# A change to a kernel

A Trainium2 kernel in raw Bass. Each change is traced through the code before it is run; then its result is given, and at the end why.

## The inputs

From the reference program:

~~~python
kernel_name = 'mk_seq_preln_d1_jaxref_r4_826e3a'
_drawn_inputs = setup_inputs
def setup_inputs(seed: int=0):
    np.random.seed(seed)
    _w = jnp.asarray
    def _L0_attn_setup():
        import jax, jax.numpy as jnp
        import numpy as np
        import math
        B, N, E, D = (4, 2048, 256, 64)
        key = jax.random.key(seed)
        kx, kq, kk, kv, ko = jax.random.split(key, 5)
        x = jax.random.normal(kx, (B, N, E), dtype=jnp.float32)
        wq = jnp.sign(jax.random.normal(kq, (D, E), dtype=jnp.float32)) / math.sqrt(E)
        wk = jnp.sign(jax.random.normal(kk, (D, E), dtype=jnp.float32)) / math.sqrt(E)
        wv = jnp.sign(jax.random.normal(kv, (D, E), dtype=jnp.float32)) / math.sqrt(E)
        wo = jnp.sign(jax.random.normal(ko, (E, D), dtype=jnp.float32)) / math.sqrt(D)
        return {'x': x, 'wq': wq, 'wk': wk, 'wv': wv, 'wo': wo}
    _L0_attn_in = _L0_attn_setup()
    def _L0_ffn_setup():
        import jax, jax.numpy as jnp
        import numpy as np
        import math
        BETA = 0.9
        THRESHOLD = 1.0
        NUM_STEPS = 5
        ALPHA = 2.0
        @jax.custom_vjp
        def spike_fn(u):
            return (u > 0).astype(u.dtype)
        def _spike_fwd(u):
            return (spike_fn(u), u)
        def _spike_bwd(u, g):
            s = jnp.pi / 2.0 * ALPHA * u
            return (g * (ALPHA / 2.0) / (1.0 + s * s),)
        spike_fn.defvjp(_spike_fwd, _spike_bwd)
        key = jax.random.key(seed)
        k1, k2, k3 = jax.random.split(key, 3)
        n_embd = 256
        x = jax.random.normal(k1, (4, 512, n_embd), dtype=jnp.float32)
        W_fc = jax.random.normal(k2, (4 * n_embd, n_embd), dtype=jnp.float32) / math.sqrt(n_embd)
        W_proj = jax.random.normal(k3, (n_embd, 4 * n_embd), dtype=jnp.float32) / math.sqrt(4 * n_embd)
        return {'x': x, 'W_fc': W_fc, 'W_proj': W_proj}
    _L0_ffn_in = _L0_ffn_setup()
    _d = {'L0_attn_x': _L0_attn_in['x'], 'L0_attn_wq': _L0_attn_in['wq'], 'L0_attn_wk': _L0_attn_in['wk'], 'L0_attn_wv': _L0_attn_in['wv'], 'L0_attn_wo': _L0_attn_in['wo'], 'L0_ffn_W_fc': _L0_ffn_in['W_fc'], 'L0_ffn_W_proj': _L0_ffn_in['W_proj']}
    _x0 = _d['L0_attn_x']
    _d['L0_attn_x'] = jax.random.normal(jax.random.fold_in(jax.random.key(seed), 1), (8, 1024, 256), dtype=_x0.dtype)
    del _x0
    return _d
def setup_inputs(seed=0):
    import zlib
    import numpy as np
    out = dict(_drawn_inputs(seed))
    spreads = {}
    factors = {}
    for name, (base, spread) in spreads.items():
        noise = np.random.default_rng([zlib.crc32(name.encode()), seed]).standard_normal(out[name].shape)
        drawn = base * np.exp(spread * noise) if base else spread * noise
        out[name] = jnp.asarray(drawn.astype(out[name].dtype))
    for name, factor in factors.items():
        out[name] = (out[name] * factor).astype(out[name].dtype)
    return out
~~~

## The kernel

This version passes the check below. Parts that the changes do not touch are left out, as marked.

~~~python
import concourse.bass as bass
from concourse import mybir
from contextlib import ExitStack
import math
import numpy as np
BATCHES, SEQ, EMB, HEAD, HID = 8, 1024, 256, 64, 1024
P = 128
GROUP = 512
TILES = GROUP // P
GROUPS = BATCHES * SEQ // GROUP
PER_BATCH = SEQ // GROUP
EC = EMB // P
FC = HID // P
GE = TILES * EMB
RING = 4
EPS = 1e-5
ATT_SCALE = math.sqrt(3.0 / HEAD)
BETA, THRESHOLD, NUM_STEPS = 0.9, 1.0, 5
UNROLL = 4
# ... lines 20 to 22 left out
def spike_counts(y):
    y, one = np.float32(y), np.float32(1.0)
    mem, count = np.float32(0.0), 0
    for _ in range(NUM_STEPS):
        reset = one if mem > np.float32(THRESHOLD) else np.float32(0.0)
        mem = np.float32(np.float32(np.float32(BETA) * mem) + y) - reset * np.float32(THRESHOLD)
        count += int(mem > np.float32(THRESHOLD))
    return count
def spike_thresholds():
    found = []
    for n in range(1, NUM_STEPS + 1):
        low, high = (int(np.float32(v).view(np.int32)) for v in (0.01, 4.0))
        while high - low > 1:
            mid = (low + high) // 2
            if spike_counts(np.int32(mid).view(np.float32)) >= n:
                high = mid
            else:
# ... lines 40 to 50 stand in the diff
            return ctx.enter_context(nc.sbuf_tensor(name, shape, dt))
        def bank(name):
            return ctx.enter_context(nc.psum_tensor(name, [P, 512], f32))
        def sem(name):
            return ctx.enter_context(nc.semaphore(name))
        wkv_raw = sb("wkv_raw", [P, EC * 2 * HEAD])
        wqq_raw = sb("wqq_raw", [P, EC * 2 * HEAD])
        wo2 = sb("wo2", [P, EMB])
        wkv_h, wkv_l = (sb(f"wkv_{s}", [P, EC, 2 * HEAD], f32r) for s in "hl")
        wqq_h, wqq_l = (sb(f"wqq_{s}", [P, EC, 2 * HEAD], f32r) for s in "hl")
# ... lines 61 to 74 stand in the diff
        eo_h, eo_l = (sb(f"eo_{s}", [P, EMB], f32r) for s in "hl")
        relu = sb("relu", [P, 2, GROUP])
        hid = sb("hid", [P, 4, GROUP])
        hid_h, hid_l = (sb(f"hid_{s}", [P, 2, FC, GROUP], f32r) for s in "hl")
        wup_raw = hid[:, :, :].rearrange("p s n -> p (s n)")
        wdn_raw = x1[:, 2:4, :].rearrange("p s n -> p (s n)")
        cnt = sb("cnt", [P, 2, 2, EMB])
        credit = sb("credit", [P, 1 + RING + 2])
# ... lines 83 to 97 stand in the diff
            return {0: work_ps[1], 2: y_ps[1]}.get(n, work_ps[0]) if isinstance(r, int) else work_ps[0]
        def kv_bank(r, n):
# ... lines 100 to 109 stand in the diff
        wdn_high, wdn_ready = sem("wdn_high"), sem("wdn_ready")
        stats_done = [sem(f"stats{n}_done") for n in (1, 2)]
# ... lines 112 to 123 stand in the diff
        att_done, x1_ready = sem("att_done"), sem("x1_ready")
        up_done, relu_done, hid_done = sem("up_done"), sem("relu_done"), sem("hid_done")
        hid_high, hid_ready = sem("hid_high"), sem("hid_ready")
        y_done, count_step, out_ready = sem("y_done"), sem("count_step"), sem("out_ready")
        last_y_done, last_step = sem("last_y_done"), sem("last_step")
        y_free = sem("y_free")
        def counted(r, first, per_round):
            assert first > 0 or isinstance(r, int), first
            return r * per_round + first
        def upto(r, n, per=1, plus=0):
            return counted(r, per * n + plus, per * UNROLL)
        def upto_batches(r, n):
# ... lines 136 to 141 stand in the diff
            with eng.Fori(0, LOOPS) as r:
                for j in range(UNROLL):
                    step(r, FIRST + j)
            for i in range(LAST, GROUPS + 1):
                step(0, i)
        def there(r, n):
            return not isinstance(r, int) or 0 <= n < GROUPS
        def is_first(r, i):
            return isinstance(r, int) and i == 0
        def is_last(r, n):
            return isinstance(r, int) and n == GROUPS - 1
        def lane(r, n, which):
            return 1 if isinstance(r, int) and n == 1 else which
# ... lines 155 to 157 left out
        @block.sync
        def _(sp):
            def load(r, n):
# ... lines 161 to 166 stand in the diff
            def store_last(first, end):
                sp.wait_ge(last_step, end * (NUM_STEPS + 1))
                n, cols = GROUPS - 1, slice(first * EMB, end * EMB)
                sp.dma_start(out_d[n, :, cols], x1[:, n % RING, cols]).then_inc(x1_free[n % RING], 16)
# ... lines 171 to 189 stand in the diff
            with sp.Fori(0, loops) as r:
                for j in range(UNROLL):
                    step(r, FIRST + j)
            for i in range(FIRST + UNROLL * loops, GROUPS):
# ... lines 194 to 197 left out
            for n, s in enumerate(x1_free):
                sp.wait_ge(s, 16 * (GROUPS // RING + 1 + 2 * (n == (GROUPS - 1) % RING)))
# ... lines 200 to 205 stand in the diff
                                    pattern=[[-1, P]], channel_multiplier=1).then_inc(ident_ready, 1)
            pool.wait_ge(half_ready, 1)
# ... lines 208 to 220 stand in the diff
                                        ALU.subtract).then_inc(hid_ready, 1)
# ... lines 222 to 245 stand in the diff
                chunks = slice(h * high.shape[1] // 2, (h + 1) * high.shape[1] // 2)
                nc.scalar.activation(high[:, chunks, :], raw.rearrange("p (k n) -> p k n", k=high.shape[1])[:, chunks, :],
                                     ACT.Copy).then_inc(out_high, 1)
            def rectify(r, i, c):
# ... lines 250 to 252 left out
                nc.scalar.activation(relu[:, c % 2, :], hid_ps[c % 2][:, :], ACT.Relu).then_inc(relu_done, 1)
# ... lines 254 to 258 left out
            def high_half(r, i, c):
                act.wait_ge(hid_done, upto(r, i, FC, c + 1))
                nc.scalar.activation(hid_h[:, i % 2, c, :], hid[:, c % 4, :], ACT.Copy).then_inc(hid_high, 1)
            def kvT_out(r, n):
                act.wait_ge(kvT_done, upto(r, n + 1))
                if there(r, n - 1):
# ... lines 265 to 274 stand in the diff
                act.wait_ge(q_done, upto(r, n + 1))
                if there(r, n - 2):
                    act.wait_ge(att_done, upto(r, n - 1))
                nc.scalar.activation(qT[:, n % 2, :], q_bank(r, n)[:, :], ACT.Copy).then_inc(q_high, 1)
            def energy_first_half(r, n):
# ... lines 280 to 282 left out
                nc.scalar.activation(energy_half[:, :], e_ps[:, 0:HEAD], ACT.Copy, scale=ATT_SCALE)\
                    .then_inc(energy_out, 1)
            def eo_high_half(r, n):
                act.wait_ge(eo_done, upto_batches(r, n + 1))
# ... lines 287 to 301 stand in the diff
                    nc.scalar.activation(x2T_h[:, n % 2, k, :], turn2_banks(r, n)[k][:, :], ACT.Copy).then_inc(x2T_high, 1)
            def first_step():
                for c in range(FC):
                    rectify(0, 0, c)
# ... lines 306 to 320 stand in the diff
                high_half(0, 0, FC - 1)
                kv_high_half(0, 3)
            def step(r, i):
                if is_first(r, i):
                    first_step()
                    return
                for c in range(FC):
# ... lines 328 to 334 left out
                    if there(r, i + 2) and closes_batch(i + 2):
                        if c == 1:
                            energy_first_half(r, i + 2)
# ... lines 338 to 344 stand in the diff
                        x2T_high_half(r, i + 1)
                if there(r, i):
# ... lines 347 to 357 stand in the diff
            kvT_out(0, 1)
            kv_high_half(0, 1)
            half_of_columns(w_loaded["up"], wup_raw, wup_h, wup_high, 1)
            energy_first_half(0, PER_BATCH - 1)
            q_high_half(0, 1)
# ... lines 363 to 368 stand in the diff
        def _(dve):
            def as_f32(half):
                return half.bitcast(f32)
            nc.vector.memset(credit[:, 0:1], 0.0).then_inc(y_free, 2)
            for n, s in enumerate(x1_free):
                nc.vector.memset(credit[:, 1 + n:2 + n], 0.0).then_inc(s, 16)
            def low_half_of_weights(out_high, raw, high, low, ready):
# ... lines 376 to 393 stand in the diff
                    last = nc.vector.bn_stats(stat[b][:, t, :], (xs, x1)[which][:, n % RING, t * EMB:(t + 1) * EMB])
                last.then_inc(stats_done[which], 1)
                dve.wait_ge(stats_done[which], upto(r, n + 1))
                nc.vector.memset(credit[:, 1 + RING + which:2 + RING + which], 0.0)
                for t in range(TILES):
                    last = nc.vector.bn_aggr(mv[b][:, t, :], stat[b][:, t, :])
                last.then_inc(aggregated[which], 1)
# ... lines 401 to 435 stand in the diff
                    last = nc.vector.tensor_tensor(x2T_l[:, n % 2, k, :], turn2_banks(r, n)[k][:, :],
                                                   as_f32(x2T_h[:, n % 2, k, :]), ALU.subtract)
                last.then_inc(x2T_ready, 1)
            def q_low_half(r, n):
                dve.wait_ge(q_high, upto(r, n + 1))
                nc.vector.tensor_tensor(qT[HEAD:P, n % 2, :], q_bank(r, n)[HEAD:P, :],
                                        as_f32(qT[HEAD:P, n % 2, :]), ALU.subtract).then_inc(q_ready, 1)
            def energy_sum(r, n):
# ... lines 444 to 446 left out
                for twice in range(2):
                    last = nc.vector.scalar_tensor_tensor(energy[:, twice, :], e_ps[:, HEAD:P], ATT_SCALE,
                                                          energy_half[:, :], ALU.mult, ALU.add)
                last.then_inc(energy_ready, 1)
# ... lines 451 to 456 left out
            def spikes(r, n, pair, ops):
                for o in ops:
# ... lines 459 to 461 left out
                    cols = slice((2 * pair + a) * EMB, (2 * pair + a + 1) * EMB)
# ... lines 463 to 479 left out
            def last_spikes(t):
                cols = slice(t * EMB, (t + 1) * EMB)
# ... lines 482 to 484 left out
                dve.wait_ge(out_ready, 2 * (GROUPS - 1))
                nc.vector.tensor_scalar(acc, y, THETA[0], None, ALU.is_gt).then_inc(last_step, 1)
                for level in range(1, NUM_STEPS):
                    dve.wait_ge(last_step, t * (NUM_STEPS + 1) + level)
                    nc.vector.scalar_tensor_tensor(acc, y, THETA[level], acc, ALU.is_gt, ALU.add)\
                        .then_inc(last_step, 1)
                dve.wait_ge(last_step, t * (NUM_STEPS + 1) + NUM_STEPS)
                nc.vector.scalar_tensor_tensor(mine, acc, 1.0 / NUM_STEPS, mine, ALU.mult, ALU.add)\
                    .then_inc(last_step, 1)
            def first_moments(r, n):
                if isinstance(r, int) and n == 0:
                    dve.wait_ge(first_pair_loaded, 16)
                else:
# ... lines 498 to 514 stand in the diff
                    first_step()
                    return
                if there(r, i + 3):
                    first_moments(r, i + 3)
                if there(r, i + 2):
# ... lines 520 to 534 stand in the diff
                    return
# ... lines 536 to 568 stand in the diff
        def _(pe):
            mm = nc.tensor.matmul
            pe.wait_ge(ident_ready, 1)
            def three(dst, a, b, start, stop):
                mm(dst, a[0], b[0], start=start, stop=False)
                mm(dst, a[0], b[1], start=False, stop=False)
                return mm(dst, a[1], b[0], start=False, stop=stop)
            def keep_warm(rounds, idle=y_ps[1]):
# ... lines 577 to 615 stand in the diff
                for t in range(TILES):
                    cols = slice(t * P, (t + 1) * P)
                    last = nc.tensor.transpose(kv_bank(r, n)[:, cols], kvT[:, cols], ident[:, :])
# ... lines 619 to 631 stand in the diff
                if not closes_batch(n):
                    if there(r, n - PER_BATCH):
                        pe.wait_ge(eo_ready, upto_batches(r, n))
                for t in range(TILES):
                    flat = [kv[:, t, s, :, :].rearrange("p h d -> p (h d)") for s in range(2)]
                    last = mm(e_ps[:, 0:P], flat[1], flat[0], start=(t == 0 and not closes_batch(n)),
                              stop=(t == TILES - 1 and closes_batch(n)))
                last.then_inc(energy_done, 1)
            def energy_times_wo(r, n):
                pe.wait_ge(energy_ready, upto_batches(r, n + 1))
                if isinstance(r, int) and n == PER_BATCH - 1:
                    pe.wait_ge(w_loaded["o"], 16)
                mm(e_ps[:, 0:EMB], energy[:, :, :].rearrange("p t d -> p (t d)"), wo2[:, :],
                   start=True, stop=True).then_inc(eo_done, 1)
            def attend(r, n):
                pe.wait_ge(eo_ready, upto_batches(r, n + PER_BATCH))
                pe.wait_ge(q_ready, upto(r, n + 2 if there(r, n + 1) and not (isinstance(r, int) and n == 1) else n + 1))
                for t in range(TILES):
# ... lines 650 to 652 left out
                    last = mm(dst, q, eo_l[:, :], start=False, stop=True)
                last.then_inc(att_done, 1)
            def project_up(r, i, c):
                if c == 0:
                    pe.wait_ge(x2T_ready, upto(r, i + 1))
# ... lines 658 to 661 left out
                for k in range(EC):
                    cols = slice(c * P, (c + 1) * P)
                    last = three(hid_ps[c % 2][:, :], (wup_h[:, k, cols], wup_l[:, k, cols]),
                                 (x2T_h[:, i % 2, k, :], x2T_l[:, i % 2, k, :]), k == 0, k == EC - 1)
                last.then_inc(up_done, 1)
            def project_down(r, n, c):
# ... lines 668 to 675 left out
                cols = slice(t * P, (t + 1) * P)
                for f in range(half * FC // 2, (half + 1) * FC // 2):
                    last = three(dst, (hid_h[:, n % 2, f, cols], hid_l[:, n % 2, f, cols]),
                                 (wdn_h[:, f, :], wdn_l[:, f, :]), f == 0, f == FC - 1)
                if c % 4 == 3:
                    last.then_inc(y_done, 1)
            def last_project_down(t, halves):
                cols = slice(t * P, (t + 1) * P)
                for half in halves:
                    pe.wait_ge(hid_ready, (GROUPS - 1) * FC + (half + 1) * FC // 2)
                    for f in range(half * FC // 2, (half + 1) * FC // 2):
                        last = three(last_banks[t][:, 0:EMB], (hid_h[:, (GROUPS - 1) % 2, f, cols],
                                                               hid_l[:, (GROUPS - 1) % 2, f, cols]),
                                     (wdn_h[:, f, :], wdn_l[:, f, :]), f == 0, f == FC - 1)
                if 1 in halves:
                    last.then_inc(last_y_done, 1)
# ... lines 692 to 699 stand in the diff
                        project_kv(0, 2)
                    if c == 3:
# ... lines 702 to 708 stand in the diff
                        turn_second(0, 1)
                    if c == 7:
                        turn_kv(0, 3)
            def step(r, i):
                if is_first(r, i):
# ... lines 714 to 723 left out
                for c in range(FC):
# ... lines 725 to 728 left out
                    if c == 0 and there(r, i + 2):
                        project_q(r, i + 2)
                    if c == 1 and there(r, i + 2):
                        energy_sum(r, i + 2)
                    if c == 2 and there(r, i + 2) and closes_batch(i + 2):
# ... lines 734 to 766 stand in the diff
    from concourse.bass_utils import run_bass_kernel_spmd
    def chunks(w):
        rows, n = w.shape
        return np.ascontiguousarray(w.reshape(rows // P, P, n).transpose(1, 0, 2).reshape(P, -1))
    x, wq, wk, wv, wo, w_fc, w_proj = (np.asarray(a) for a in (
# ... lines 772 to 777 stand in the diff
        "w_up": chunks(w_fc.T),
        "w_down": chunks(w_proj.T),
# ... lines 780 to 783 left out
    out = nc.dram_tensor("out_dram", (BATCHES * SEQ, EMB), mybir.dt.float32, kind="ExternalOutput").ap()
    build(nc, *args, out)
    r = run_bass_kernel_spmd(nc, [{f"{n}_dram": a for n, a in arrays.items()}], core_ids=[0])
    return r.results[0]["out_dram"].reshape(BATCHES, SEQ, EMB)
~~~

## The check

Each version is built for the chip and then run in the instruction-level simulator with its race detector on. The run must end, and the outputs must be finite and agree with the reference within bounds. A version can fail by a data race, a semaphore race, a deadlock, NaN or inf, wrong values, a read of memory that it has not written, or a refusal by the build. The simulator fills memory that was never written with NaN and refuses most reads of bytes that still belong to an earlier tile. The race detector takes semaphore waits and drains, with what follows from them, as order. Queue order serves between TensorE's matmuls and transposes, except in the row-tile case below; on another engine it does not order a compute instruction's write after an earlier compute instruction's read, whatever the distance. It also counts as data races, when nothing orders them, two engines on one PSUM bank and 32-partition quadrant, reads included; two matmuls from different row tiles of one tiling mode into one bank and quadrant; and two Pool instructions in which different Q7 cores both read or both write the same 16 partitions, the cores being counted from each operand's start partition. A wait on an engine's compute instruction covers its earlier compute instructions. Most reads of SBUF or PSUM bytes last written under another tensor's name are refused, padding included.

## Change 1, to the kernel above

~~~diff
--- before.py
+++ after.py
@@ -40,11 +40,12 @@
                 low = mid
         found.append(float(np.int32(low).view(np.float32)))
     return found
-def build(nc, x, w_kv, w_qq, w_o, w_up, w_down, out):
+def build(nc, x, x_turned, w_kv, w_qq, w_o, w_up, w_down, out):
     f32, f32r = mybir.dt.float32, mybir.dt.float32r
     ACT, ALU = mybir.ActivationFunctionType, mybir.AluOpType
     THETA = spike_thresholds()
     x_d = x.rearrange("(g p t) e -> g p (t e)", p=P, t=TILES)
+    xT_d = x_turned.rearrange("(g p) n -> g p n", p=P)
     out_d = out.rearrange("(g p t) e -> g p (t e)", p=P, t=TILES)
     with ExitStack() as ctx:
         def sb(name, shape, dt=f32):
@@ -61,14 +62,16 @@
         wup_h, wup_l = (sb(f"wup_{s}", [P, EC, HID], f32r) for s in "hl")
         wdn_h, wdn_l = (sb(f"wdn_{s}", [P, FC, EMB], f32r) for s in "hl")
         ident = sb("ident", [P, P])
+        averager = sb("averager", [P, P])
         xs = sb("xs", [P, RING, GE])
         x1 = sb("x1", [P, RING, GE])
-        xn = sb("xn", [P, GE])
         x2n = sb("x2n", [P, GE])
-        xnT_h, xnT_l = (sb(f"xnT_{s}", [P, 2, EC, GROUP], f32r) for s in "hl")
+        xT_h, xT_l = (sb(f"xT_{s}", [P, 2, EC, GROUP], f32r) for s in "hl")
         x2T_h, x2T_l = (sb(f"x2T_{s}", [P, 2, EC, GROUP], f32r) for s in "hl")
         qT = sb("qT", [P, 2, GROUP], f32r)
         kvT = sb("kvT", [P, GROUP])
+        kv_scaled = sb("kv_scaled", [P, GROUP])
+        xT_raw = sb("xT_raw", [P, EC, GROUP])
         kv = sb("kv", [P, TILES, 2, 2, HEAD], f32r)
         energy_half = sb("energy_half", [P, HEAD])
         energy = sb("energy", [P, 2, HEAD])
@@ -83,15 +86,18 @@
         stat = [sb(f"stat{n}", [P, TILES, 6]) for n in (1, 2)]
         mv = [sb(f"mv{n}", [P, TILES, 2]) for n in (1, 2)]
         ve = [sb(f"ve{n}", [P, TILES]) for n in (1, 2)]
-        rstd = [sb(f"rstd{n}", [P, TILES]) for n in (1, 2)]
+        rstd1 = sb("rstd1", [P, RING, TILES])
+        rstd2 = sb("rstd2", [P, TILES])
         neg_half = sb("neg_half", [P, TILES])
         hid_ps = [bank(f"hid_ps{n}") for n in range(2)]
         y_ps = [bank(f"y_ps{n}") for n in range(2)]
         work_ps = [bank(f"work_ps{n}") for n in range(2)]
         kv_ps = bank("kv_ps")
         e_ps = bank("e_ps")
-        def turn_banks(r, n):
-            return {1: hid_ps, 2: y_ps}.get(n, work_ps) if isinstance(r, int) else work_ps
+        def turned(r, n):
+            if isinstance(r, int) and n == 1:
+                return x2n[:, :].rearrange("p (k n) -> p k n", k=EC)
+            return xT_raw[:, :, :]
         def turn2_banks(r, n):
             return {0: y_ps}.get(n, work_ps) if isinstance(r, int) else work_ps
         def q_bank(r, n):
@@ -100,10 +106,13 @@
             return {1: y_ps[0]}.get(n, kv_ps) if isinstance(r, int) else kv_ps
         last_banks = work_ps + hid_ps
         first_pair_loaded = sem("first_pair_loaded")
+        xT_loaded = [sem(f"xT_loaded{n}") for n in range(2)]
         x_loaded = [sem(f"x_loaded{n}") for n in range(RING)]
         x1_free = [sem(f"x1_free{n}") for n in range(RING)]
         w_loaded = {n: sem(f"w_loaded_{n}") for n in ("kv", "qq", "o", "up", "down")}
         ident_zero, ident_ready, half_ready = sem("ident_zero"), sem("ident_ready"), sem("half_ready")
+        averager_ready, mean_done = sem("averager_ready"), sem("mean_done")
+        wkv_centred, wqq_centred = sem("wkv_centred"), sem("wqq_centred")
         wkv_high, wkv_ready = sem("wkv_high"), sem("wkv_ready")
         wqq_high, wqq_ready = sem("wqq_high"), sem("wqq_ready")
         wup_high, wup_ready = sem("wup_high"), sem("wup_ready")
@@ -112,12 +121,11 @@
         moments_ready = [sem(f"moments{n}_ready") for n in (1, 2)]
         aggregated = [sem(f"moments{n}_aggregated") for n in (1, 2)]
         rstd_ready = [sem(f"rstd{n}_ready") for n in (1, 2)]
-        norm_ready = [sem("xn_ready"), sem("x2n_ready")]
-        norm_turned = [sem("xn_turned"), sem("x2n_turned")]
-        xnT_high, xnT_ready = sem("xnT_high"), sem("xnT_ready")
+        x2n_ready, x2n_turned = sem("x2n_ready"), sem("x2n_turned")
+        xT_high, xT_ready = sem("xT_high"), sem("xT_ready")
         x2T_high, x2T_ready = sem("x2T_high"), sem("x2T_ready")
         kvT_done, kvT_ready = sem("kvT_done"), sem("kvT_ready")
-        kv_turned, kv_high, kv_ready = sem("kv_turned"), sem("kv_high"), sem("kv_ready")
+        kv_turned, kv_in_scale, kv_high, kv_ready = sem("kv_turned"), sem("kv_in_scale"), sem("kv_high"), sem("kv_ready")
         q_done, q_high, q_ready = sem("q_done"), sem("q_high"), sem("q_ready")
         energy_done, energy_out, energy_ready = sem("energy_done"), sem("energy_out"), sem("energy_ready")
         eo_done, eo_high, eo_ready = sem("eo_done"), sem("eo_high"), sem("eo_ready")
@@ -136,6 +144,8 @@
             return counted(r, n // PER_BATCH, UNROLL // PER_BATCH)
         def upto_slot(r, n):
             return counted(r, 16 * (n // RING + 1), 16 * UNROLL // RING)
+        def upto_pair(r, n):
+            return counted(r, 16 * (n // 2 + 1), 16 * UNROLL // 2)
         def steps(eng, step):
             for i in range(0, FIRST):
                 step(0, i)
@@ -161,6 +171,11 @@
                 if there(r, n - RING):
                     sp.wait_ge(x1_ready, upto(r, n - RING + 1))
                 sp.dma_start(xs[:, n % RING, :], x_d[r * UNROLL + n, :, :]).then_inc(x_loaded[n % RING], 16)
+            def load_turned(r, n):
+                if there(r, n - 2):
+                    sp.wait_ge(xT_ready, upto(r, n) if not isinstance(r, int) or n > 2 else 1)
+                sp.dma_start(turned(r, n).rearrange("p k n -> p (k n)"), xT_d[r * UNROLL + n, :, :])\
+                    .then_inc(xT_loaded[n % 2], 16)
             def store(r, n):
                 sp.wait_ge(out_ready, upto(r, n + 1, 2))
                 sp.dma_start(out_d[r * UNROLL + n, :, :], x1[:, n % RING, :]).then_inc(x1_free[n % RING], 16)
@@ -171,19 +186,25 @@
             def step(r, i):
                 if there(r, i + RING + 1):
                     load(r, i + RING + 1)
+                if there(r, i + RING) and not (isinstance(r, int) and i < 0):
+                    load_turned(r, i + RING)
                 if there(r, i - 1):
                     store(r, i - 1)
+            sp.dma_start(wkv_raw[:, :], w_kv).then_inc(w_loaded["kv"], 16)
+            load_turned(0, 0)
+            sp.dma_start(wqq_raw[:, :], w_qq).then_inc(w_loaded["qq"], 16)
             for pair, loaded in enumerate((first_pair_loaded, x_loaded[0])):
                 cols = slice(pair * GE // 2, (pair + 1) * GE // 2)
                 sp.dma_start(xs[:, 0, cols], x_d[0, :, cols]).then_inc(loaded, 16)
+            load_turned(0, 1)
             load(0, 1)
-            sp.dma_start(wkv_raw[:, :], w_kv).then_inc(w_loaded["kv"], 16)
-            sp.dma_start(wqq_raw[:, :], w_qq).then_inc(w_loaded["qq"], 16)
             sp.dma_start(wup_raw, w_up).then_inc(w_loaded["up"], 16)
             sp.dma_start(wdn_raw, w_down).then_inc(w_loaded["down"], 16)
             sp.dma_start(wo2[:, :], w_o).then_inc(w_loaded["o"], 16)
             load(0, 2)
+            load_turned(0, 2)
             load(0, 3)
+            load_turned(0, 3)
             for i in range(-1, FIRST):
                 step(0, i)
             loops = (GROUPS - RING - 1 - FIRST) // UNROLL
@@ -200,6 +221,7 @@
         @block.gpsimd
         def _(pool):
             nc.gpsimd.memset(ident[:, :], 0.0).then_inc(ident_zero, 1)
+            nc.gpsimd.memset(averager[:, :], 1.0 / EMB).then_inc(averager_ready, 1)
             nc.gpsimd.memset(neg_half[:, :], -0.5).then_inc(half_ready, 1)
             pool.wait_ge(ident_zero, 1)
             nc.gpsimd.affine_select(out=ident[:, :], in_=ident[:, :], compare_op=ALU.not_equal, fill=1.0, base=0,
@@ -208,13 +230,20 @@
             def inverse_deviation(r, n, which):
                 pool.wait_ge(moments_ready[which], upto(r, n + 1))
                 b = lane(r, n, which)
-                nc.gpsimd.tensor_tensor(rstd[b][:, :], ve[b][:, :], neg_half[:, :], ALU.pow)\
+                power = rstd2[:, :] if which else rstd1[:, n % RING, :]
+                nc.gpsimd.tensor_tensor(power, ve[b][:, :], neg_half[:, :], ALU.pow)\
                     .then_inc(rstd_ready[which], 1)
             def low_half_of_weights(out_high, raw, high, low, ready, h):
                 pool.wait_ge(out_high, h + 1)
                 chunks = slice(h * high.shape[1] // 2, (h + 1) * high.shape[1] // 2)
                 nc.gpsimd.tensor_tensor(low[:, chunks, :], raw.rearrange("p (k n) -> p k n", k=low.shape[1])[:, chunks, :],
                                         high[:, chunks, :].bitcast(f32), ALU.subtract).then_inc(ready, 1)
+            def xT_low_half(r, n):
+                for k in range(EC):
+                    pool.wait_ge(xT_high, upto(r, n, EC, k + 1))
+                    last = nc.gpsimd.tensor_tensor(xT_l[:, n % 2, k, :], turned(r, n)[:, k, :],
+                                                   xT_h[:, n % 2, k, :].bitcast(f32), ALU.subtract)
+                last.then_inc(xT_ready, 1)
             def low_half(r, i, c):
                 pool.wait_ge(hid_high, upto(r, i, FC, c + 1))
                 nc.gpsimd.tensor_tensor(hid_l[:, i % 2, c, :], hid[:, c % 4, :], hid_h[:, i % 2, c, :].bitcast(f32),
@@ -222,24 +251,27 @@
             def step(r, i):
                 for c in range(FC):
                     if c == 1 and there(r, i + 3):
-                        inverse_deviation(r, i + 3, 0)
+                        inverse_deviation(r, 2 if is_first(r, i) else i + 3, 0)
                     if c == 4 and there(r, i + 1):
                         inverse_deviation(r, i + 1, 1)
                     if there(r, i):
                         low_half(r, i, c)
+                if is_first(r, i):
+                    inverse_deviation(r, 3, 0)
+            xT_low_half(0, 0)
             inverse_deviation(0, 0, 0)
+            xT_low_half(0, 1)
             inverse_deviation(0, 1, 0)
             low_half_of_weights(wup_high, wup_raw, wup_h, wup_l, wup_ready, 0)
             low_half_of_weights(wup_high, wup_raw, wup_h, wup_l, wup_ready, 1)
             low_half_of_weights(wdn_high, wdn_raw, wdn_h, wdn_l, wdn_ready, 0)
             low_half_of_weights(wdn_high, wdn_raw, wdn_h, wdn_l, wdn_ready, 1)
-            inverse_deviation(0, 2, 0)
             inverse_deviation(0, 0, 1)
             steps(pool, step)
         @block.scalar
         def _(act):
-            def high_half_of_weights(loaded, raw, high, out_high):
-                act.wait_ge(loaded, 16)
+            def high_half_of_weights(centred, raw, high, out_high):
+                act.wait_ge(centred, 1)
                 nc.scalar.activation(high[:, :, :], raw, ACT.Copy).then_inc(out_high, 1)
             def half_of_columns(loaded, raw, high, out_high, h):
                 act.wait_ge(loaded, 16)
@@ -265,10 +297,10 @@
                     act.wait_ge(kv_turned, upto(r, n))
                 nc.scalar.activation(kvT[:, :], kv_bank(r, n)[:, :], ACT.Copy).then_inc(kvT_ready, 1)
             def kv_high_half(r, n):
-                act.wait_ge(kv_turned, upto(r, n + 1))
+                act.wait_ge(kv_in_scale, upto(r, n + 1))
                 if there(r, n - 1):
                     act.wait_ge(energy_done, upto(r, n))
-                src = kv_bank(r, n)[:, :].rearrange("p (a d) -> p a d", d=HEAD)
+                src = kv_scaled[:, :].rearrange("p (a d) -> p a d", d=HEAD)
                 dst = kv[:, :, :, 0, :].rearrange("p t s d -> p (t s) d")
                 nc.scalar.activation(dst, src, ACT.Copy).then_inc(kv_high, 1)
             def q_high_half(r, n):
@@ -287,15 +319,15 @@
                 if there(r, n - 2):
                     act.wait_ge(att_done, upto(r, n - 1))
                 nc.scalar.activation(eo_h[:, :], e_ps[:, 0:EMB], ACT.Copy).then_inc(eo_high, 1)
-            def xnT_high_half(r, n):
-                act.wait_ge(norm_turned[0], upto(r, n + 1))
+            def xT_high_half(r, n):
+                act.wait_ge(xT_loaded[n % 2], upto_pair(r, n))
                 if there(r, n - 2):
                     act.wait_ge(q_done, upto(r, n - 1))
-                    act.wait_ge(kvT_done, upto(r, n - 1))
                 for k in range(EC):
-                    nc.scalar.activation(xnT_h[:, n % 2, k, :], turn_banks(r, n)[k][:, :], ACT.Copy).then_inc(xnT_high, 1)
+                    nc.scalar.activation(xT_h[:, n % 2, k, :], turned(r, n)[:, k, :], ACT.Copy)\
+                        .then_inc(xT_high, 1)
             def x2T_high_half(r, n):
-                act.wait_ge(norm_turned[1], upto(r, n + 1))
+                act.wait_ge(x2n_turned, upto(r, n + 1))
                 if there(r, n - 2):
                     act.wait_ge(up_done, upto(r, n - 1, FC))
                 for k in range(EC):
@@ -306,15 +338,13 @@
                     if c:
                         high_half(0, 0, c - 1)
                     square(0, 0, c)
-                    if c == 0:
-                        xnT_high_half(0, 2)
                     if c == 2:
                         kvT_out(0, 2)
                     if c == 3:
                         q_high_half(0, 2)
                     if c == 4:
                         kv_high_half(0, 2)
-                        xnT_high_half(0, 3)
+                        xT_high_half(0, 3)
                     if c == 6:
                         kvT_out(0, 3)
                         x2T_high_half(0, 1)
@@ -338,7 +368,7 @@
                         if c == 2:
                             eo_high_half(r, i + 2)
                     if c == 4 and there(r, i + 3):
-                        xnT_high_half(r, i + 3)
+                        xT_high_half(r, i + 3)
                     if c == 6 and there(r, i + 3):
                         kvT_out(r, i + 3)
                     if c == 6 and there(r, i + 1):
@@ -347,11 +377,11 @@
                     high_half(r, i, FC - 1)
                 if there(r, i + 3):
                     kv_high_half(r, i + 3)
-            high_half_of_weights(w_loaded["kv"], wkv_raw[:, :], wkv_h, wkv_high)
-            high_half_of_weights(w_loaded["qq"], wqq_raw[:, :], wqq_h, wqq_high)
-            xnT_high_half(0, 0)
+            xT_high_half(0, 0)
+            high_half_of_weights(wkv_centred, wkv_raw[:, :], wkv_h, wkv_high)
+            high_half_of_weights(wqq_centred, wqq_raw[:, :], wqq_h, wqq_high)
+            xT_high_half(0, 1)
             kvT_out(0, 0)
-            xnT_high_half(0, 1)
             kv_high_half(0, 0)
             half_of_columns(w_loaded["up"], wup_raw, wup_h, wup_high, 0)
             q_high_half(0, 0)
@@ -363,6 +393,7 @@
             eo_high_half(0, PER_BATCH - 1)
             half_of_columns(w_loaded["down"], wdn_raw, wdn_h, wdn_high, 0)
             half_of_columns(w_loaded["down"], wdn_raw, wdn_h, wdn_high, 1)
+            xT_high_half(0, 2)
             x2T_high_half(0, 0)
             steps(act, step)
         @block.vector
@@ -376,18 +407,35 @@
                 dve.wait_ge(out_high, 1)
                 nc.vector.tensor_tensor(low[:, :, :], raw.rearrange("p (k n) -> p k n", k=low.shape[1]),
                                         as_f32(high[:, :, :]), ALU.subtract).then_inc(ready, 1)
+            def centre_weights(loaded, raw, first, centred):
+                dve.wait_ge(loaded, 16)
+                dve.wait_ge(mean_done, first + 1)
+                w = raw.rearrange("p (k n) -> p k n", k=EC)
+                mean = hid_ps[first][:, 0:2 * HEAD].unsqueeze(1).broadcast_to([P, EC, 2 * HEAD])
+                nc.vector.tensor_tensor(w, w, mean, ALU.subtract).then_inc(centred, 1)
+            def kv_scale(r, n):
+                dve.wait_ge(kv_turned, upto(r, n + 1))
+                dve.wait_ge(rstd_ready[0], upto(r, n + 1))
+                if there(r, n - 1):
+                    dve.wait_ge(kv_ready, upto(r, n))
+                by_token = rstd1[:, n % RING, :].unsqueeze(2).broadcast_to([P, TILES, 2 * HEAD])
+                nc.vector.tensor_tensor(kv_scaled[:, :].rearrange("p (t d) -> p t d", t=TILES),
+                                        kv_bank(r, n)[:, :].rearrange("p (t d) -> p t d", t=TILES),
+                                        by_token, ALU.mult).then_inc(kv_in_scale, 1)
             def kv_low_half(r, n):
                 dve.wait_ge(kv_high, upto(r, n + 1))
-                src = kv_bank(r, n)[:, :].rearrange("p (a d) -> p a d", d=HEAD)
+                src = kv_scaled[:, :].rearrange("p (a d) -> p a d", d=HEAD)
                 high = kv[:, :, :, 0, :].rearrange("p t s d -> p (t s) d")
                 low = kv[:, :, :, 1, :].rearrange("p t s d -> p (t s) d")
                 nc.vector.tensor_tensor(low, src, as_f32(high), ALU.subtract).then_inc(kv_ready, 1)
             def moments(r, n, which):
                 b = lane(r, n, which)
                 if there(r, n - 1) and b == which:
-                    dve.wait_ge(norm_ready[which], upto(r, n, 2))
+                    dve.wait_ge(rstd_ready[which], upto(r, n))
+                    if which:
+                        dve.wait_ge(x2n_ready, upto(r, n, 2))
                 if isinstance(r, int) and which == 1 and n == 0:
-                    dve.wait_ge(norm_ready[0], 4)
+                    dve.wait_ge(rstd_ready[0], 2)
                 for t in range(TILES):
                     if t == TILES // 2 and isinstance(r, int) and n == 0 and which == 0:
                         dve.wait_ge(x_loaded[0], 16)
@@ -401,35 +449,34 @@
                 dve.wait_ge(aggregated[which], upto(r, n + 1))
                 nc.vector.tensor_scalar(ve[b][:, :], mv[b][:, :, 1], EPS, None, ALU.add)\
                     .then_inc(moments_ready[which], 1)
-            def normalise(r, n, which):
-                b = lane(r, n, which)
-                dve.wait_ge(rstd_ready[which], upto(r, n + 1))
-                if there(r, n - 1) and b == which:
-                    dve.wait_ge(norm_turned[which], upto(r, n))
-                if isinstance(r, int) and which == 1 and n == 0:
-                    dve.wait_ge(norm_turned[0], 2)
+            def normalise(r, n):
+                dve.wait_ge(rstd_ready[1], upto(r, n + 1))
+                if there(r, n - 1):
+                    dve.wait_ge(x2n_turned, upto(r, n))
+                else:
+                    dve.wait_ge(xT_ready, 2)
                 for t in range(TILES):
                     cols = slice(t * EMB, (t + 1) * EMB)
-                    last = nc.vector.tensor_scalar((xn, x2n)[b][:, cols], (xs, x1)[which][:, n % RING, cols],
-                                                   mv[b][:, t, 0:1], rstd[b][:, t:t + 1],
-                                                   ALU.subtract, ALU.mult)
+                    last = nc.vector.tensor_scalar(x2n[:, cols], x1[:, n % RING, cols], mv[1][:, t, 0:1],
+                                                   rstd2[:, t:t + 1], ALU.subtract, ALU.mult)
                     if t % 2:
-                        last.then_inc(norm_ready[which], 1)
+                        last.then_inc(x2n_ready, 1)
             def residual(r, n):
                 dve.wait_ge(att_done, upto(r, n + 1))
                 dve.wait_ge(x1_free[n % RING], upto_slot(r, n))
-                for k in range(2):
-                    cols = slice(k * 512, (k + 1) * 512)
-                    last = nc.vector.tensor_tensor(x1[:, n % RING, cols], work_ps[k][:, :], xs[:, n % RING, cols],
-                                                   ALU.add)
+                for t in range(TILES):
+                    cols = slice(t * EMB, (t + 1) * EMB)
+                    att = work_ps[t // 2][:, (t % 2) * EMB:(t % 2 + 1) * EMB]
+                    last = nc.vector.scalar_tensor_tensor(x1[:, n % RING, cols], att, rstd1[:, n % RING, t:t + 1],
+                                                          xs[:, n % RING, cols], ALU.mult, ALU.add)
                 last.then_inc(x1_ready, 1)
                 dve.wait_ge(x1_ready, upto(r, n + 1))
-            def xnT_low_half(r, n):
+            def xT_low_half(r, n):
                 for k in range(EC):
-                    dve.wait_ge(xnT_high, upto(r, n, EC, k + 1))
-                    last = nc.vector.tensor_tensor(xnT_l[:, n % 2, k, :], turn_banks(r, n)[k][:, :],
-                                                   as_f32(xnT_h[:, n % 2, k, :]), ALU.subtract)
-                last.then_inc(xnT_ready, 1)
+                    dve.wait_ge(xT_high, upto(r, n, EC, k + 1))
+                    last = nc.vector.tensor_tensor(xT_l[:, n % 2, k, :], turned(r, n)[:, k, :],
+                                                   as_f32(xT_h[:, n % 2, k, :]), ALU.subtract)
+                last.then_inc(xT_ready, 1)
             def x2T_low_half(r, n):
                 for k in range(EC):
                     dve.wait_ge(x2T_high, upto(r, n, EC, k + 1))
@@ -498,17 +545,17 @@
                     dve.wait_ge(x_loaded[n % RING], upto_slot(r, n))
                 moments(r, n, 0)
             def first_step():
-                normalise(0, 2, 0)
-                xnT_low_half(0, 2)
-                first_moments(0, 3)
+                first_moments(0, 2)
                 residual(0, 1)
                 moments(0, 1, 1)
+                q_low_half(0, 2)
+                kv_scale(0, 2)
                 kv_low_half(0, 2)
-                normalise(0, 3, 0)
-                q_low_half(0, 2)
-                normalise(0, 1, 1)
-                xnT_low_half(0, 3)
+                normalise(0, 1)
+                xT_low_half(0, 3)
                 x2T_low_half(0, 1)
+                first_moments(0, 3)
+                kv_scale(0, 3)
                 kv_low_half(0, 3)
             def step(r, i):
                 if is_first(r, i):
@@ -520,15 +567,13 @@
                     q_low_half(r, i + 2)
                 if there(r, i + 2) and closes_batch(i + 2):
                     energy_sum(r, i + 2)
-                if there(r, i + 3):
-                    normalise(r, i + 3, 0)
                 if there(r, i + 2) and closes_batch(i + 2):
                     eo_low_half(r, i + 2)
                 if there(r, i + 1):
                     residual(r, i + 1)
                     moments(r, i + 1, 1)
                 if there(r, i + 3):
-                    xnT_low_half(r, i + 3)
+                    xT_low_half(r, i + 3)
                 if is_last(r, i - 1):
                     for t in range(TILES):
                         last_spikes(t)
@@ -536,33 +581,34 @@
                 if there(r, i - 1):
                     spikes(r, i - 1, 0, range(0, PAIR_OPS // 2))
                 if there(r, i + 1):
-                    normalise(r, i + 1, 1)
+                    normalise(r, i + 1)
                 if there(r, i - 1):
                     spikes(r, i - 1, 0, range(PAIR_OPS // 2, PAIR_OPS))
                 if there(r, i + 1):
                     x2T_low_half(r, i + 1)
                 if there(r, i + 3):
+                    kv_scale(r, i + 3)
                     kv_low_half(r, i + 3)
                 if there(r, i - 1):
                     spikes(r, i - 1, 1, range(PAIR_OPS))
+            centre_weights(w_loaded["kv"], wkv_raw[:, :], 0, wkv_centred)
             first_moments(0, 0)
-            normalise(0, 0, 0)
+            low_half_of_weights(wkv_high, wkv_raw[:, :], wkv_h, wkv_l, wkv_ready)
+            centre_weights(w_loaded["qq"], wqq_raw[:, :], 1, wqq_centred)
+            low_half_of_weights(wqq_high, wqq_raw[:, :], wqq_h, wqq_l, wqq_ready)
             first_moments(0, 1)
-            low_half_of_weights(wkv_high, wkv_raw[:, :], wkv_h, wkv_l, wkv_ready)
-            xnT_low_half(0, 0)
-            normalise(0, 1, 0)
-            low_half_of_weights(wqq_high, wqq_raw[:, :], wqq_h, wqq_l, wqq_ready)
-            xnT_low_half(0, 1)
+            kv_scale(0, 0)
             kv_low_half(0, 0)
             q_low_half(0, 0)
+            kv_scale(0, 1)
             kv_low_half(0, 1)
             energy_sum(0, PER_BATCH - 1)
             q_low_half(0, 1)
             eo_low_half(0, PER_BATCH - 1)
-            first_moments(0, 2)
             residual(0, 0)
             moments(0, 0, 1)
-            normalise(0, 0, 1)
+            xT_low_half(0, 2)
+            normalise(0, 0)
             x2T_low_half(0, 0)
             steps(dve, step)
         @block.tensor
@@ -577,39 +623,30 @@
                 with pe.Fori(0, rounds) as _:
                     for _ in range(UNROLL):
                         nc.tensor.transpose(idle[:, 0:P], ident[:, :], ident[:, :])
-            def turn_first(r, n):
-                if isinstance(r, int) and n == 2:
-                    pe.wait_ge(x2T_ready, 1)
-                if n >= 3 or not isinstance(r, int):
-                    pe.wait_ge(x1_ready, upto(r, n - 1))
+            def average_weights(loaded, raw, first):
+                pe.wait_ge(loaded, 16)
+                for k in range(EC):
+                    last = mm(hid_ps[first][:, 0:2 * HEAD], averager[:, :], raw[:, k * 2 * HEAD:(k + 1) * 2 * HEAD],
+                              start=(k == 0), stop=(k == EC - 1))
+                last.then_inc(mean_done, 1)
+            def turn_second(r, n):
                 for t in range(TILES):
                     if t % 2 == 0:
-                        pe.wait_ge(norm_ready[0], upto(r, n, 2, t // 2 + 1))
-                    for k in range(EC):
-                        at = t * EMB + k * P
-                        last = nc.tensor.transpose(turn_banks(r, n)[k][:, t * P:(t + 1) * P],
-                                                   (xn, x2n)[lane(r, n, 0)][:, at:at + P], ident[:, :])
-                last.then_inc(norm_turned[0], 1)
-            def turn_second(r, n):
-                if there(r, n + 2) and turn2_banks(r, n) is work_ps:
-                    pe.wait_ge(xnT_ready, upto(r, n + 3))
-                for t in range(TILES):
-                    if t % 2 == 0:
-                        pe.wait_ge(norm_ready[1], upto(r, n, 2, t // 2 + 1))
+                        pe.wait_ge(x2n_ready, upto(r, n, 2, t // 2 + 1))
                     for k in range(EC):
                         at = t * EMB + k * P
                         last = nc.tensor.transpose(turn2_banks(r, n)[k][:, t * P:(t + 1) * P], x2n[:, at:at + P],
                                                    ident[:, :])
-                last.then_inc(norm_turned[1], 1)
+                last.then_inc(x2n_turned, 1)
             def project_kv(r, n):
-                pe.wait_ge(xnT_ready, upto(r, n + 1))
+                pe.wait_ge(xT_ready, upto(r, n + 1))
                 if there(r, n - 2):
                     pe.wait_ge(kv_ready, upto(r, n))
                 if isinstance(r, int) and n == 0:
                     pe.wait_ge(wkv_ready, 1)
                 for k in range(EC):
                     last = three(kv_bank(r, n)[:, :], (wkv_h[:, k, :], wkv_l[:, k, :]),
-                                 (xnT_h[:, n % 2, k, :], xnT_l[:, n % 2, k, :]), k == 0, k == EC - 1)
+                                 (xT_h[:, n % 2, k, :], xT_l[:, n % 2, k, :]), k == 0, k == EC - 1)
                 last.then_inc(kvT_done, 1)
             def turn_kv(r, n):
                 pe.wait_ge(kvT_ready, upto(r, n + 1))
@@ -619,13 +656,13 @@
                 last.then_inc(kv_turned, 1)
             def project_q(r, n):
                 if isinstance(r, int) and n < 3:
-                    pe.wait_ge(xnT_ready, n + 1)
+                    pe.wait_ge(xT_ready, n + 1)
                     pe.wait_ge(wqq_ready, 1)
                 else:
                     pe.wait_ge(x2T_ready, upto(r, n - 1))
                 for k in range(EC):
                     last = three(q_bank(r, n)[:, :], (wqq_h[:, k, :], wqq_l[:, k, :]),
-                                 (xnT_h[:, n % 2, k, :], xnT_l[:, n % 2, k, :]), k == 0, k == EC - 1)
+                                 (xT_h[:, n % 2, k, :], xT_l[:, n % 2, k, :]), k == 0, k == EC - 1)
                 last.then_inc(q_done, 1)
             def energy_sum(r, n):
                 pe.wait_ge(kv_ready, upto(r, n + 1))
@@ -692,8 +729,6 @@
             def first_step():
                 for c in range(FC):
                     project_up(0, 0, c)
-                    if c == 0:
-                        turn_first(0, 2)
                     if c == 1:
                         attend(0, 1)
                     if c == 2:
@@ -702,7 +737,6 @@
                         project_q(0, 2)
                     if c == 4:
                         turn_kv(0, 2)
-                        turn_first(0, 3)
                     if c == 6:
                         energy_sum(0, 2)
                         project_kv(0, 3)
@@ -734,33 +768,32 @@
                         energy_times_wo(r, i + 2)
                     if c == 3 and there(r, i + 1):
                         attend(r, i + 1)
-                    if c == 4 and there(r, i + 3):
-                        turn_first(r, i + 3)
                     if c == 6 and there(r, i + 3):
                         project_kv(r, i + 3)
                     if c == 6 and there(r, i + 1):
                         turn_second(r, i + 1)
                     if c == 7 and there(r, i + 3):
                         turn_kv(r, i + 3)
-            keep_warm(9)
-            turn_first(0, 0)
-            keep_warm(2)
+            keep_warm(4)
+            pe.wait_ge(averager_ready, 1)
+            average_weights(w_loaded["kv"], wkv_raw, 0)
+            average_weights(w_loaded["qq"], wqq_raw, 1)
+            keep_warm(4)
             project_kv(0, 0)
-            turn_first(0, 1)
+            project_q(0, 0)
             turn_kv(0, 0)
-            project_q(0, 0)
             project_kv(0, 1)
+            project_q(0, 1)
+            turn_kv(0, 1)
             energy_sum(0, 0)
-            turn_kv(0, 1)
-            project_q(0, 1)
             energy_sum(0, 1)
-            keep_warm(2)
+            keep_warm(4)
             energy_times_wo(0, PER_BATCH - 1)
             keep_warm(2)
             attend(0, 0)
-            keep_warm(8)
+            keep_warm(16)
             turn_second(0, 0)
-            keep_warm(2, work_ps[1])
+            keep_warm(4, work_ps[1])
             steps(pe, step)
 def kernel(L0_attn_x, L0_attn_wq, L0_attn_wk, L0_attn_wv, L0_attn_wo, L0_ffn_W_fc, L0_ffn_W_proj):
     import concourse.bacc as bacc
@@ -772,6 +805,7 @@
         L0_attn_x, L0_attn_wq, L0_attn_wk, L0_attn_wv, L0_attn_wo, L0_ffn_W_fc, L0_ffn_W_proj))
     arrays = {
         "x": np.ascontiguousarray(x.reshape(-1, EMB)),
+        "x_turned": np.ascontiguousarray(x.reshape(GROUPS, P, TILES, EC, P).transpose(0, 4, 3, 2, 1).reshape(GROUPS * P, -1)),
         "w_kv": chunks(np.concatenate([wk.T, wv.T], axis=1)),
         "w_qq": chunks(np.concatenate([wq.T, wq.T], axis=1)),
         "w_o": np.concatenate([wo.T, wo.T], axis=0),
~~~

### Trace

1. Hunks in order.
 - `build` takes `x_turned`; `xT_d` views it.
 - SBUF: `averager`, `kv_scaled`, `xT_raw` in, `xn` out; `xnT_*` becomes `xT_*`; `rstd` becomes `rstd1` (4 slots) and `rstd2`. `turned` puts group 1 in `x2n`.
 - Semaphores: `xT_loaded`, `averager_ready`, `mean_done`, `w*_centred`, `kv_in_scale`; `norm_*` become `x2n_*`.
 - SP: `load_turned`, new load order.
 - Pool: averager memset, `xT_low_half` for groups 0 and 1, moved `inverse_deviation`.
 - ACT: halves from `turned` and `kv_scaled`; weights wait for centring.
 - DVE: `centre_weights`, `kv_scale`, scaled `residual`, `normalise` for norm 2 only.
 - PE: `average_weights`; `turn_first` gone; prologue reordered.
 - Host: `x_turned` array.

2. Is the algebra kept? Sum over e of (x−m)·w equals sum of x·(w−w̄), so centring the weight columns replaces subtracting the mean. The averager holds 1/256 and two K=128 matmuls accumulate, giving w̄ on every partition. K and V each get `rstd1`; q does not, and `residual` multiplies the attention output by `rstd1`. The result is the same function.

3. Is the token order the same? `transpose(0, 4, 3, 2, 1)` gives rows (g, e within chunk) and columns k·512 + t·128 + p. The removed transposes wrote bank k, columns t·128 + p. `kv_scale` multiplies columns t·128… by `rstd1[p, n%4, t]`, and token p·4+t is that one.

4. Space, in bytes per partition. Raw weights and `wo2` 3072; kv and qq halves 4096; up and down halves 32768; `ident`, `averager` 1024; `xs`, `x1` 32768; `x2n` 4096; `xT`, `x2T` halves 32768; `qT` 4096, `kvT` 2048, `kv_scaled` 2048, `xT_raw` 4096; `kv` 4096; energies 768; `eo` 2048; `relu` 4096; `hid` 8192; `hid_h/l` 65536; `cnt` 4096. These make 211712. The small tiles add about 412, or 480 if each rounds to 32 bytes: about 212192. The Trainium skill gives 224 KiB less 16 KiB, which is 212992. It fits with roughly 800 bytes left.

5. Weight centring. PE waits `averager_ready` and `w_loaded`; means go to `hid_ps[0]` and `hid_ps[1]`. DVE waits `mean_done` ≥ 1, then ≥ 2, so PE has finished reading raw before the in-place write, and DVE reads one bank while PE may write only the other. ACT waits `centred`. The subtract has one PSUM input, as the skill's PSUM page requires. `project_up(0,0,0)` rewrites `hid_ps` only after `x2T_ready` ≥ 1, which DVE posts later.

6. `xT_raw` reuse. `load_turned(0,2)` waits `xT_ready` ≥ 1 (group 0 read); group 3 waits ≥ 3, group 4 waits ≥ 4. Group 1 lies in `x2n`; `normalise(0,0)` takes `dve.wait_ge(xT_ready, 2)`, and the Pool read that posts it followed ACT's. `upto_pair`: groups 0, 2, 4 on sem 0 give 16, 32, 48; 32 per round of four. Load n+2 is issued after n was consumed, so the DMA counts do not mix.

7. Can `xT_ready` be met by different increments? Pool posts 1 and 2, DVE posts 3 onward. Before `xT_low_half(0,2)`, DVE ran `kv_scale(0,1)`, which waited `kv_turned` ≥ 2; `turn_kv(0,1)` follows `project_kv(0,1)`, which waited `xT_ready` ≥ 2. The third increment is ordered after the second.

8. The removed `kvT_done` wait in `xT_high_half`. It keeps `q_done` ≥ n−1. PE runs kv0, q0, kv1, q1, then kv2, q2, kv3, with q3 in step 1: each q follows its kv, and matmuls complete in program order. `xT_h[0]` at n=2 also needs Pool's read done; q0 waited `xT_ready` ≥ 1. `xT_l` is written after `xT_high`, so it inherits this.

9. Removed waits on `work_ps`. `turn_second` lost `xnT_ready`, which guarded the turned x in those banks. Its remaining predecessor is `attend(i+1)`, read by `residual(i+1)`, and `x2n_ready` is posted later by DVE. `attend(i+1)` waits `q_ready` for i+3 groups, so q's bank has been read. `project_q(0,2)` into `y_ps[1]` follows `project_up(0,0,0)`; the transposes there were read by then.

10. `kv_scaled`. Writer `kv_scale(n)` waits `kv_ready` ≥ n; `kv_low_half` had waited `kv_high`, so both readers are past. ACT waits `kv_in_scale` ≥ n+1. `project_kv(n)` for n ≥ 2 waits `kv_ready` ≥ n, which covers the earlier reads of `kv_ps` in `kv_scale`.

11. Statistics. Group 1's first norm uses lane 1; `moments(0,0,1)` waits `rstd_ready[0]` ≥ 2 before reusing `ve[1]`. Groups 2, 3, 4 wait 2, 3, 4. For `mv[1]`, `moments(n,1)` waits `x2n_ready` ≥ 2n, closing `normalise`'s reads and also `rstd2`. `rstd1` slot n%4 is rewritten after `moments_ready[0]` ≥ n+1; DVE had done `residual(n−4)` by then. `residual(n)` reads what `kv_scale(n)` already waited for.

12. Deadlock in the prologue? ACT turns x0, then weights kv; DVE centres kv, takes moments 0, makes the low half, then centres qq. Pool posts x0, takes power 0, then x1. PE's kv0 and q0 have their inputs; `turn_kv(0)` feeds `kv_scale(0)`. `turn_kv(0,1)` now precedes `energy_sum(0,0)`, which needs only `kv_ready` 1; ACT's `kv_high_half(0,1)` needs `energy_done` 1 and `kv_in_scale` 2, both ahead of it. No cycle in the printed lines.

13. Deadlock in step 0? DVE takes moments 2; Pool's c=1 power feeds `kv_scale(0,2)`, whose `kv_turned` comes at PE c=4. Pool's c=4 power needs only `hid_high` 4, which ACT posts before `kv_high_half(0,2)`. PE c=6 needs `xT_ready` 4; DVE posts that after `normalise(0,1)`, on ACT's c=4 copy and SP's group-3 load (`xT_ready` ≥ 3, from the prologue). Moments 3 follow; Pool's last power needs `hid_high` 8, posted before ACT's final `kv_high_half(0,3)`. It completes.

14. Middle step i=5 and the tail. SP loads x group 10 after `residual(6)`, and turned group 9 after `xT_ready` 9 (group 8, same DVE step). ACT needs group 9 only in step 6. In the tail, `there` drops groups above 15 on every engine; at i=11 the last turned load is 15.

15. Weighing. The riskiest access is `normalise(0,0)` overwriting `x2n` while it holds turned group 1; `dve.wait_ge(xT_ready, 2)` closes it. The narrow space total remains the main residual risk, along with lines left out. No fault follows from the printed lines; the forecast is that the version will pass.

Verdict before the run: it passes the check (chance of passing: 84 in 100).

### Result

The version passed the check.

## Why change 1 passed

A near version deadlocked:

~~~text
DeadlockException: Deadlock detected!
simulate(): machine quiescent with 52 timeline(s) still parked — deadlock:
  core 0 I-1300: parked on SemWait { wait: SyncWait { sync_type: semaphore, id: 147, ant_name: Some("kv_turned"), wait_mode: sem_ge_imm, wait_value: Some(1), wait_reg: None }, receive_overhead_ns: 11 }
  core 0 I-228: parked on SemWait { wait: SyncWait { sync_type: semaphore, id: 127, ant_name: Some("wup_high"), wait_mode: sem_ge_imm, wait_value: Some(1), wait_reg: None }, receive_overhead_ns: 35 }
[cut]
~~~

From that version to this one (the hunks that bear on the fault; 7 others are left out):

~~~diff
--- before.py
+++ after.py
@@ -595,7 +596,7 @@
             low_half_of_weights(wkv_high, wkv_raw[:, :], wkv_h, wkv_l, wkv_ready)
             centre_weights(w_loaded["qq"], wqq_raw[:, :], 1, wqq_centred)
+            low_half_of_weights(wqq_high, wqq_raw[:, :], wqq_h, wqq_l, wqq_ready)
             first_moments(0, 1)
             kv_scale(0, 0)
-            low_half_of_weights(wqq_high, wqq_raw[:, :], wqq_h, wqq_l, wqq_ready)
             kv_low_half(0, 0)
             q_low_half(0, 0)
~~~

The easiest place to break is the prologue loop between the tensor and vector queues. PE runs `project_kv(0, 0)`, `project_q(0, 0)`, `turn_kv(0, 0)`. `project_q(0, 0)` holds at `pe.wait_ge(wqq_ready, 1)`, so the first `kv_turned` cannot come before `wqq_ready`. DVE posts `wqq_ready` with `low_half_of_weights(wqq_high, wqq_raw[:, :], wqq_h, wqq_l, wqq_ready)`, and `kv_scale(0, 0)` waits for `kv_turned`. The version that passed places that low half before `first_moments(0, 1)` and `kv_scale(0, 0)`, so the loop stays open.

The near version placed it after `kv_scale(0, 0)`. DVE then waits for `kv_turned`, PE for `wqq_ready`, and DVE cannot reach the instruction that posts it. I-1300, parked on `kv_turned` at 1, is likely that `kv_scale(0, 0)`. I-228, parked on `wup_high` at 1, is likely Pool's weight low half downstream: ACT is held in `kv_high_half(0, 0)` on `kv_in_scale`, ahead of the copy posting `wup_high`. The printed part of the message shows no `wqq_ready` wait; that link comes from the code.

The deciding rule is the code's: in each engine's stream, a wait must not precede the instruction on which its own increment depends.

On a chip. No chip run of this version is shown, and a pass in the simulator leaves that open.

The trace in hindsight. The forecast was right. Step 12 decided it, but only partly: "PE's kv0 and q0 have their inputs" is true, yet it never names `wqq_ready` or that its low half stands before `kv_scale(0, 0)`, the very order that failed in the near version.

Step 13 is false in "Pool's c=4 power needs only `hid_high` 4": `inverse_deviation(0, 1, 1)` also waits for `moments_ready[1]` at 2, which DVE posts in `moments(0, 1, 1)`, before `kv_scale(0, 2)`. The conclusion stands.

Step 9's "`attend(i+1)` waits `q_ready` for i+3 groups" fails at two ends: `attend(0, 1)` waits for 2, by `not (isinstance(r, int) and n == 1)`, and the last group's attend waits for 16. Its conclusion stands, since group 2's q lies in `y_ps[1]` and no group 16 exists.

Step 13 also rests on `rectify` and `project_up`, partly left out. The pass settles, for the simulator, step 15's doubts about space and left-out lines; step 4's 212192 bytes recounts.

To carry over. When queue order is rearranged so that one matmul group stands ahead of a transpose, list what each engine must have posted for that group, and check that no engine waits for the transpose before posting it.
